# A change to a kernel

A Trainium2 kernel in raw Bass. Each change is traced through the code before it is run; then its result is given, and at the end why.

## The inputs

From the reference program:

~~~python
kernel_name = 'mk_xattn_ffn_d1_seqx_r4_842b16'
~~~

The reference program's inputs, by name, type and shape:

~~~text
x: float32 [8, 512, 256]
ctx_1024: float32 [8, 512, 256]
L0_xattn_wq: float32 [256, 256]
L0_xattn_bq: float32 [256]
L0_xattn_wk: float32 [256, 256]
L0_xattn_bk: float32 [256]
L0_xattn_wv: float32 [256, 256]
L0_xattn_bv: float32 [256]
L0_xattn_wo: float32 [256, 256]
L0_xattn_bo: float32 [256]
L0_ffn_Wg: float32 [256, 8]
L0_ffn_bg: float32 [8]
L0_ffn_W1: float32 [8, 256, 512]
L0_ffn_b1: float32 [8, 512]
L0_ffn_W2: float32 [8, 512, 256]
L0_ffn_b2: float32 [8, 256]
~~~

## The kernel

This version passes the check below. Parts that the changes do not touch are left out, as marked.

~~~python
from contextlib import ExitStack
import concourse.bass as bass
import concourse.mybir as mybir
from concourse.alu_op_type import AluOpType as ALU
ACT = mybir.ActivationFunctionType
AX = mybir.AxisListType
F32 = mybir.dt.float32
F32R = mybir.dt.float32r
BF16 = mybir.dt.bfloat16
I32 = mybir.dt.int32
P = 128
B, S, D = 8, 512, 256
H, DH = 16, 16
NT = S // P
DC = D // P
HPG = 4
NG = H // HPG
G = NG * B
HPF = P // DH
EPS = 1e-5
SCALE = DH ** -0.5
HALF = 64
PARTS = 3
# ... lines 24 to 42 stand in the diff
LAST_ROUTE_POST = {(3, 2): "softmax", (3, 3): "first", (3, 4): "second", (3, 5): "gates"}
SPLIT = {("K", 0): 0, ("Q", 0): 1, ("Q", 1): 2, ("K", 1): 3}
E, TOPK, HID = 8, 2, 512
HC = HID // P
TEMP, GATE_EPS = 5.0, 1e-9
TOKENS = B * S
CAP = TOKENS + P
ROWS = E * CAP + P
GATE0, TOKEN, ROW_W = D, D + E, D + E + 1
# ... lines 52 to 54 left out
AHEAD = 8
# ... lines 56 to 59 left out
class Chain:
    def __init__(self, eng, sem, length, n):
        self.eng, self.sem, self.length, self.base, self.k = eng, sem, length, length * n, 0
    def link(self, instruction):
        self.k += 1
        instruction.then_inc(self.sem, 1)
        self.eng.wait_ge(self.sem, self.base + self.k)
    def end(self):
        assert self.k == self.length, (self.k, self.length)
def units(i, g, p):
# ... lines 70 to 77 stand in the diff
        if 0 <= b < B and (g, p) in table:
            out.append((table[g, p], b))
    return out
# ... lines 81 to 96 left out
def build(nc, x, ctx_kv, wqT, bq, wkT, bk, wvT, bv, woT, bo, wg, bg, w1, b1, w2, b2, out):
    with ExitStack() as stack:
        def sb(name, shape, dt=F32):
            return stack.enter_context(nc.sbuf_tensor(name, shape, dt))
        def sem(name):
            return stack.enter_context(nc.semaphore(name))
# ... lines 103 to 109 left out
        before = sb("before", [P, P], BF16)
# ... lines 111 to 115 left out
        pad = sb("pad", [P, ROW_W])
        xg = sb("xg", [P, NT, ROW_W])
# ... lines 118 to 141 left out
        n_up = sb("n_up", [P, E], I32)
        n_sh = sb("n_sh", [P, E], I32)
        n_tiles = sb("n_tiles", [P, E])
# ... lines 145 to 153 stand in the diff
        rstd = sb("rstd", [P, NT])
        mhalf = sb("mhalf", [P, NT])
        stats2 = sb("stats2", [P, NT, 6])
# ... lines 157 to 159 left out
        with ExitStack() as attention:
            def att(name, shape, dt=F32):
                return attention.enter_context(nc.sbuf_tensor(name, shape, dt))
# ... lines 163 to 170 left out
            bk_sb = att("bk_sb", [P, DC])
            bv_sb = att("bv_sb", [P, D])
            qk32 = att("qk32", [P, 2, S])
            qk_hi = att("qk_hi", [P, 2, S], F32R)
            qk_lo = att("qk_lo", [P, 2, S], F32R)
            q_st = att("q_st", [P, H // 2, S], F32R)
            k_st = att("k_st", [P, H // 2, S], F32R)
            probs = att("probs", [P, NT, HPG, S])
# ... lines 179 to 187 stand in the diff
        w1_hi = sb("w1_hi", [P, E, DC, HID], F32R)
        w2_hi = sb("w2_hi", [P, E, HC, D], F32R)
        b1_sb = sb("b1_sb", [P, E, HID])
        b2_sb = sb("b2_sb", [P, E, D])
# ... lines 192 to 208 left out
        y_raw = sb("y_raw", [P, 2, D])
        y_sb = sb("y_sb", [P, RING, D])
        ring = [stack.enter_context(nc.psum_tensor(f"ring{n}", [P, 2, S], F32)) for n in range(RINGS)]
        ps_pv = stack.enter_context(nc.psum_tensor("ps_pv", [P, S], F32))
        ps_x = stack.enter_context(nc.psum_tensor("ps_x", [P, S], F32))
        ps_h = [ring[0][:, n, :] for n in range(2)]
        ps_ht = [ring[1][:, n, :] for n in range(2)]
        ps_y = [ring[2][:, n, :] for n in range(2)]
# ... lines 217 to 228 stand in the diff
        x_in = [sem(f"x_in{b}") for b in range(B)]
        kv_in, qk_weights_in = sem("kv_in"), sem("qk_weights_in")
        ones_set, ident_set, bq_scaled = sem("ones_set"), sem("ident_set"), sem("bq_scaled")
        ones_in = sem("ones_in")
        max_full, max_free = sem("max_full"), sem("max_free")
        st_full, exp_done = sem("st_full"), sem("exp_done")
        pv_done, o_out = sem("pv_done"), sem("o_out")
        split_done = sem("split_done")
        q_stored, k_stored = sem("q_stored"), sem("k_stored")
        stack_in = [sem(f"stack_in{g}") for g in range(NG)]
# ... lines 239 to 245 stand in the diff
        passed_dve, passed_pool, passed_sp = sem("passed_dve"), sem("passed_pool"), sem("passed_sp")
        ln2_chain, ln2_stats, rstd2_done, xg_done = sem("ln2_chain"), sem("ln2_stats"), sem("rstd2_done"), sem("xg_done")
# ... lines 248 to 266 left out
        def _(sp):
# ... lines 268 to 271 left out
            def load_kv(b):
                if b > 0:
                    sp.wait_ge(full["CT1"], b)
                sp.dma_start(kv[:], kv_tiles[:, b * NT:(b + 1) * NT, :]).then_inc(kv_in, 16)
            def load_stack(b, g):
                if b > 0:
                    sp.wait_ge(st_full, NP * (NG * (b - 1) + g + 1))
                    sp.wait_ge(max_full, NP * (NG * (b - 1) + g + 1))
                for dst, src, stored in ((k_st, k_dram, k_stored), (q_st, q_dram, q_stored)):
                    sp.wait_ge(stored, 16 * PARTS * (2 * b + g // 2 + 1))
                    settle(sp, passed_sp)
                    for h in range(2):
# ... lines 284 to 292 stand in the diff
                sp.wait_ge(split_done, 8 * b + 2 * (SPLIT[kind, f] + 1))
                settle(sp, passed_sp)
                for part, src in enumerate(order):
                    sp.dma_start(dram[bass.ds(b, 1), f, part * DH:(part + 1) * DH].rearrange("o d g r h s -> (o d g r h) s"),
                                 src[:, n, :].bitcast(F32)).then_inc(stored, 16)
# ... lines 298 to 307 stand in the diff
                sp.dma_start(out_tiles[:, b * NT:(b + 1) * NT, :],
                             x_all[:, b * NT:(b + 1) * NT, :]).then_inc(out_done, 16)
            def load_w2(e, last=False):
                sp.wait_ge(out_done, 16 * (e + 1))
                sp.wait_ge(xg_done, NT * (e + 1))
# ... lines 313 to 342 stand in the diff
            load_x(0)
            for w, src, bias, bsrc in ((wk_sb, wkT, bk_sb, bk), (wq_sb, wqT, bq_sb, bq)):
                sp.dma_start(w[:], src.rearrange("(c p) n -> p c n", p=P)).then_inc(qk_weights_in, 16)
                sp.dma_start(bias[:], bsrc.rearrange("(c p) -> p c", p=P), allow_slow_non_contiguous=True).then_inc(qk_weights_in, 16)
            for dst, src in ((wv_sb, wvT), (wo_sb, woT)):
                sp.dma_start(dst[:], src.rearrange("(c p) n -> p c n", p=P)).then_inc(weights_in, 16)
            sp.dma_start(wg_sb[:], wg.rearrange("(c p) e -> p c e", p=P)).then_inc(weights_in, 16)
            for dst, src in ((bg_sb, bg), (bv_sb, bv), (bo_sb, bo)):
                sp.dma_start(dst[:], src.partition_broadcast(P)).then_inc(weights_in, 16)
# ... lines 352 to 358 stand in the diff
            load_stack(0, 0)
            load_stack(0, 1)
            load_kv(1)
            store_parts("Q", 0, 1)
            store_parts("K", 0, 1)
            load_stack(0, 2)
            load_stack(0, 3)
            put_max(0, 0)
            load_x(2)
            sp.wait_ge(pool_const, 11)
# ... lines 369 to 374 stand in the diff
            sp.wait_ge(pv_done, NT * G)
            sp.dma_start(b1_sb[:], b1.rearrange("e h -> (e h)").partition_broadcast(P).rearrange("p (e h) -> p e h", e=E)).then_inc(b12_in, 16)
            sp.dma_start(b2_sb[:], b2.rearrange("e h -> (e h)").partition_broadcast(P).rearrange("p (e h) -> p e h", e=E)).then_inc(b12_in, 16)
            sp.wait_ge(pad_rows_done, 1)
            for e in range(E):
                row = sp.value_load(pad_rows[0:1, e:e + 1], min_val=0, max_val=ROWS - P)
                sp.dma_start(xs_dram[bass.ds(row, P), :], pad[:]).then_inc(padded, 16)
# ... lines 382 to 385 left out
            def load_rows(j):
                if j >= AHEAD:
                    sp.wait_ge(f_added[j % RING], added_by(j - AHEAD))
                row = sp.value_load(row_tab[0:1, j:j + 1], min_val=0, max_val=ROWS - P)
                sp.dma_start(xs[:, j % AHEAD, :], xs_dram[bass.ds(row, P), :]).then_inc(xs_in[j % AHEAD], 16)
            for j in range(TILES):
# ... lines 392 to 398 stand in the diff
            nc.gpsimd.memset(mhalf[:], -0.5).then_inc(pool_chain, 1)
            nc.gpsimd.memset(ident[:], 0.0).then_inc(pool_chain, 1)
            pool.wait_ge(pool_chain, 2)
            nc.gpsimd.affine_select(out=ident[:], in_=ident[:], compare_op=ALU.not_equal, fill=1.0, base=0,
                                    pattern=[[-1, P]], channel_multiplier=1).then_inc(ident_set, 1)
            nc.gpsimd.memset(v_aug[:], 0.0).then_inc(pool_chain, 1)
            pool.wait_ge(pool_chain, 3)
            nc.gpsimd.memset(v_aug[:, :, :, DH:DH + 1], 1.0).then_inc(pool_chain, 1)
            pool.wait_ge(pool_chain, 4)
# ... lines 408 to 420 left out
            nc.gpsimd.tensor_scalar(region[:], region[:], 8.0, None, ALU.mult).then_inc(pool_const, 1)
            nc.gpsimd.memset(pad[:, TOKEN:TOKEN + 1].bitcast(I32), NO_TOKEN).then_inc(pool_const, 1)
            def ln2(b):
                pool.wait_ge(ln2_stats, b + 1)
                nc.gpsimd.tensor_tensor(rstd2[:], veps2[:], mhalf[:], ALU.pow).then_inc(rstd2_done, 1)
                if b > 0:
                    pool.wait_ge(scattered, 16 * TOPK * NT * b)
                    pool.wait_ge(full["XG1"], b)
# ... lines 429 to 431 left out
                nc.gpsimd.tensor_copy(xg[:, :, TOKEN].bitcast(I32), token[:]).then_inc(token_chain, 1)
                if b < B - 1:
                    pool.wait_ge(rstd2_done, b + 1)
                    for t in range(NT):
                        nc.gpsimd.tensor_scalar(xg[:, t, 0:D], x_all[:, b * NT + t, :], mv2[:, t, 0:1], rstd2[:, t:t + 1],
                                                ALU.subtract, ALU.mult).then_inc(xg_done, 1)
                pool.wait_ge(token_chain, 2 * b + 1)
                nc.gpsimd.tensor_scalar(token[:], token[:], float(S), None, ALU.add).then_inc(token_chain, 1)
            def scatter(b):
# ... lines 441 to 443 left out
                for k in range(TOPK):
                    for t in range(NT):
                        pool.indirect_dma_start(out=xs_dram, out_offset=bass.IndirectOffsetOnAxis(ap=rows[:, k, t:t + 1], axis=0),
                                                in_=xg[:, t, :], in_offset=None).then_inc(scattered, 16)
            def ln(b):
                pool.wait_ge(stats_done, b + 1)
                nc.gpsimd.tensor_tensor(rstd[:], veps[:], mhalf[:], ALU.pow).then_inc(rstd_done, 1)
                if b > 0:
                    pool.wait_ge(rstd_done, b + 1)
                    pool.wait_ge(full["XT1"], b)
                    for t in range(NT):
                        nc.gpsimd.tensor_scalar(xn[:, t, :], x_all[:, b * NT + t, :], mv[:, t, 0:1], rstd[:, t:t + 1],
                                                ALU.subtract, ALU.mult).then_inc(xn_done, 1)
            def add_bo(b):
# ... lines 458 to 461 left out
                nc.gpsimd.tensor_tensor(xs, xs, bo_sb[:].unsqueeze(1).to_broadcast([P, NT, D]), ALU.add).then_inc(bo_added, 1)
            def split(kind, b, f):
                n, k = 1 if kind == "K" else 0, 8 * b + 2 * SPLIT[kind, f]
                for part in (("",) if (kind, f) == ("Q", 1) else ("a", "b")):
                    pool.wait_ge(done[f"{kind}{f}{part}"], b + 1)
                pool.wait_ge((q_stored, k_stored)[n], 16 * PARTS * (2 * b + f))
                settle(pool, passed_pool)
                nc.gpsimd.tensor_copy(qk_hi[:, n, :], qk32[:, n, :]).then_inc(split_done, 1)
                pool.wait_ge(split_done, k + 1)
                nc.gpsimd.tensor_tensor(qk_lo[:, n, :], qk32[:, n, :], qk_hi[:, n, :].bitcast(F32),
                                        ALU.subtract).then_inc(split_done, 1)
            def place_v(b, g):
                if b == 0 and g == 0:
                    pool.wait_ge(weights_in, 16 * 6)
                if g == 0:
                    pool.wait_ge(done["V0"], b + 1)
                    pool.wait_ge(done["V1"], b + 1)
                if b > 0:
                    pool.wait_ge(pv_done, NT * (NG * (b - 1) + g) + NT)
                settle(pool, passed_pool)
                heads = slice(HPG * DH * g, HPG * DH * (g + 1))
                nc.gpsimd.tensor_tensor(
                    v_aug[:, :, HPG * g:HPG * (g + 1), 0:DH],
                    v_flat[:, :, heads].rearrange("p t (h d) -> p t h d", d=DH),
                    bv_sb[:, heads].rearrange("p (h d) -> p h d", d=DH).unsqueeze(1).to_broadcast([P, NT, HPG, DH]),
                    ALU.add).then_inc(v_in, 1)
            def body(i):
                if i > 0:
# ... lines 490 to 506 stand in the diff
                    for g in range(3):
                        place_v(i + 1, g)
# ... lines 509 to 512 left out
            for g in range(NG):
# ... lines 514 to 540 left out
        def _(act):
# ... lines 542 to 544 left out
            def misc(name, b):
                kind = name[:2]
                act.wait_ge(full[name], b + 1)
                if kind == "XT" or kind == "CT":
                    if b > 0:
                        act.wait_ge(full["Q1" if kind == "XT" else "V1"], b)
                    dst = (xnT if kind == "XT" else kvT)[:, int(name[2]), :]
                    nc.scalar.copy(dst, ps_x[:]).then_inc(done[name], 1)
                elif name[0] == "V":
                    if b > 0:
                        act.wait_ge(v_in, NG * b)
                    nc.scalar.copy(v_flat[:, 2 * int(name[1]):2 * int(name[1]) + 2, :],
                                   ps_x[:].rearrange("p (t d) -> p t d", d=D)).then_inc(done[name], 1)
                elif name[0] in "QK":
                    f = int(name[1])
                    earlier = 8 * b + 2 * SPLIT[name[0], 0] + 2 if f else 8 * (b - 1) + 2 * SPLIT[name[0], 1] + 2
                    if earlier > 0:
                        act.wait_ge(split_done, earlier)
                    half = {"": slice(0, S), "a": slice(0, S // 2), "b": slice(S // 2, S)}[name[2:]]
                    if name[0] == "Q":
                        nc.scalar.activation(qk32[:, 0, half], ps_x[:, half], ACT.Identity, bias=bq_sb[:, f:f + 1],
                                             scale=SCALE).then_inc(done[name], 1)
                    else:
                        nc.scalar.activation(qk32[:, 1, half], ps_x[:, half], ACT.Identity,
# ... lines 569 to 592 stand in the diff
                    for p in range(NP):
                        kt, jp = divmod(p, 2)
                        act.wait_ge(st_full, NP * u + p + 1)
                        if jp == 0 and u > 0:
                            act.wait_ge(pv_done, NT * (u - 1) + kt + 1)
                        nc.scalar.activation(probs[:, kt, 2 * jp:2 * jp + 2, :], ring[st_op(u, p) % RINGS][:],
                                             ACT.Exp).then_inc(exp_done, 1)
                        if p == 0 and u > 0:
                            take_o(u - 1)
# ... lines 602 to 608 stand in the diff
            for name in ("CT0", "CT1", "K0a", "K0b", "XT0", "XT1", "Q0a", "Q0b", "Q1", "K1a", "K1b", "V0", "V1"):
                misc(name, 0)
            misc("MT", 0)
# ... lines 612 to 619 stand in the diff
            act.wait_ge(pv_done, NT * G)
            act.wait_ge(w2_in, 16 * (E - 1))
            for e in range(E // 2):
                high_w2(e)
            for name in ("XG0", "XG1"):
                misc(name, B - 1)
# ... lines 626 to 630 left out
            def high_xt(j):
# ... lines 632 to 634 left out
                nc.scalar.copy(xsT_hi[:, j % 2], ps_xt[j % 2][:, 0:DC * P].rearrange("p (c t) -> p c t", t=P)).then_inc(f_xt_hi, 1)
            def high_ht(j):
# ... lines 637 to 639 left out
                nc.scalar.copy(hT_hi[:, j % 2], ps_ht[j % 2].rearrange("p (c t) -> p c t", t=P)).then_inc(f_ht_hi, 1)
# ... lines 641 to 655 left out
        def _(dve):
            def reduce_max(v, p):
                kt, jp = divmod(p, 2)
# ... lines 659 to 665 stand in the diff
                    n = int(part[5])
                    if n == 0:
# ... lines 668 to 670 left out
                    last.then_inc(ln_chain, 1)
                elif part == "sums":
                    dve.wait_ge(ln_chain, 3 * b + 2)
# ... lines 674 to 678 left out
                    last.then_inc(ln_chain, 1)
                    dve.wait_ge(ln_chain, 3 * b + 3)
                    nc.vector.tensor_scalar(veps[:], mv[:, :, 1], EPS, None, ALU.add).then_inc(stats_done, 1)
            def apply_first():
                dve.wait_ge(rstd_done, 1)
# ... lines 684 to 705 stand in the diff
                elif name[:2] == "OP":
                    t = int(name[2])
                    dve.wait_ge(full[name], b + 1)
                    dve.wait_ge(bo_added, b + 1)
                    xs = x_all[:, b * NT + t, :]
                    nc.vector.tensor_tensor(xs, xs, ps_x[:, (t % 2) * D:(t % 2 + 1) * D], ALU.add).then_inc(done[name], 1)
            def ln2(part, b):
                if part[:5] == "stats":
                    n = int(part[5])
                    dve.wait_ge(done["OP1" if n == 0 else "OP3"], b + 1)
                    dve.wait_ge(done["OP0" if n == 0 else "OP2"], b + 1)
# ... lines 717 to 720 left out
                else:
                    dve.wait_ge(ln2_chain, 3 * b + 2)
                    if b > 0:
                        dve.wait_ge(xg_done, NT * b)
# ... lines 725 to 730 left out
            def apply_last(b):
                dve.wait_ge(rstd2_done, b + 1)
                dve.wait_ge(scattered, 16 * TOPK * NT * b)
                dve.wait_ge(full["XG1"], b)
                for t in range(NT):
                    nc.vector.tensor_scalar(xg[:, t, 0:D], x_all[:, b * NT + t, :], mv2[:, t, 0:1], rstd2[:, t:t + 1],
                                            ALU.subtract, ALU.mult).then_inc(xg_done, 1)
# ... lines 738 to 741 left out
            def route_logits(b):
                if not (isinstance(b, int) and b == 0):
                    dve.wait_ge(exp_out, b)
                dve.wait_ge(full["LG"], b + 1)
                nc.vector.tensor_tensor(lg[:], ps_x[:, 0:NT * E].rearrange("p (t e) -> p t e", e=E), over_tiles(bg_sb[:]),
                                        ALU.add).then_inc(done["LG"], 1)
                dve.wait_ge(done["LG"], b + 1)
# ... lines 749 to 793 left out
            def route_rows(b):
# ... lines 795 to 797 left out
                v.tensor_tensor(row_of[:], ps_x[:, 0:NT * E].rearrange("p (t e) -> p t e", e=E), over_tiles(region[:]),
                                ALU.add).then_inc(done["PX"], 1)
                dve.wait_ge(done["PX"], b + 1)
# ... lines 801 to 809 left out
            def split_first(kind, f):
                n, k = 1 if kind == "K" else 0, 2 * SPLIT[kind, f]
                for part in (("",) if (kind, f) == ("Q", 1) else ("a", "b")):
                    dve.wait_ge(done[f"{kind}{f}{part}"], 1)
# ... lines 814 to 819 left out
            def high_w1(e):
                dve.wait_ge(w1_in, 16 * E)
                dve.wait_ge(v_in, NG * B)
# ... lines 823 to 829 left out
            def body(i):
                last = i == B - 1
                for g in range(NG):
                    u = NG * i + g
                    for p in range(NP):
                        if last and g >= 2:
                            e, low = divmod(NP * (g - 2) + p, 2)
                            if low:
                                low_w1(e)
                            else:
# ... lines 840 to 847 stand in the diff
                        if i > 0 and (g, p) in (LAST_LN2 if last else LN2):
                            ln2((LAST_LN2 if last else LN2)[g, p], i - 1)
# ... lines 850 to 853 left out
            for part in ("stats0", "stats1", "sums"):
                ln(part, 0)
            apply_first()
            for part in ("stats0", "stats1", "sums"):
                ln(part, 1)
            for kind, f in SPLIT:
                split_first(kind, f)
            for v in range(2):
                for p in range(NP):
# ... lines 863 to 869 stand in the diff
            apply_last(B - 1)
            def low_w2(e):
# ... lines 872 to 881 left out
            dve.wait_ge(full["CN"], 1)
# ... lines 883 to 908 left out
            v.tensor_scalar(need[:], need_sh[:], 1.0, 16.0, ALU.max, ALU.mult).then_inc(need_done, 1)
# ... lines 910 to 928 left out
            def take_y(j, e):
# ... lines 930 to 937 left out
                v.tensor_scalar(y_sb[:, j % RING, :], y_raw[:, j % 2, :],
                                xs[:, j % AHEAD, bass.ds(e + GATE0, 1)], None, ALU.mult).then_inc(f_scaled, 1)
# ... lines 940 to 954 left out
        def _(pe):
            last = [None]
            def claim(name, value):
                if last[0] is not None:
                    pe.wait_ge(done[last[0][0]], last[0][1])
                last[0] = (name, value)
            def slot(n):
                held = occupant(n)
                if held is not None:
                    kind, u, p = held
                    pe.wait_ge(exp_done if kind == "ST" else max_free, NP * u + p + 1)
                return ring[n % RINGS]
            def score(v, p):
# ... lines 968 to 974 stand in the diff
                    mm = nc.tensor.matmul(ps[:, h, :], q_st[lo:lo + HALF, 2 * g + jp, kt * P:(kt + 1) * P],
                                          k_st[lo:lo + HALF, 2 * g + jp, :], start=True, stop=True)
                mm.then_inc(max_full, 1)
            def score_t(u, p):
# ... lines 979 to 985 stand in the diff
                    mm = nc.tensor.matmul(ps[:, h, :], k_st[lo:lo + HALF, 2 * g + jp, kt * P:(kt + 1) * P],
                                          q_st[lo:lo + HALF, 2 * g + jp, :], start=True, stop=True)
                mm.then_inc(st_full, 1)
            def pv(u, kt):
                b, g = divmod(u, NG)
                pe.wait_ge(exp_done, NP * u + 2 * (kt + 1))
                if kt == 0:
                    if u > 0:
                        pe.wait_ge(o_out, u)
                    pe.wait_ge(v_in, NG * b + g + 1)
                for j in range(HPG):
                    mm = nc.tensor.matmul(ps_pv[2 * DH * j:2 * DH * (j + 1), :], v_aug[:, kt, HPG * g + j, :],
                                          probs[:, kt, j, :], start=(kt == 0), stop=(kt == NT - 1))
                mm.then_inc(pv_done, 1)
            def misc(name, b):
# ... lines 1001 to 1017 stand in the diff
                    for t in range(NT):
                        mm = nc.tensor.transpose(ps_x[:, t * P:(t + 1) * P], src[:, t, c * P:(c + 1) * P], ident[:])
                    mm.then_inc(full[name], 1)
                elif name[0] in "QK":
                    f = int(name[1])
                    w, act_t, t_name = (wq_sb, xnT, "XT") if name[0] == "Q" else (wk_sb, kvT, "CT")
                    half = {"": slice(0, S), "a": slice(0, S // 2), "b": slice(S // 2, S)}[name[2:]]
                    claim(name, b + 1)
                    pe.wait_ge(done[t_name + "0"], b + 1)
                    pe.wait_ge(done[t_name + "1"], b + 1)
                    for c in range(DC):
                        mm = nc.tensor.matmul(ps_x[:, half], w[:, c, f * P:(f + 1) * P], act_t[:, c, half],
                                              start=(c == 0), stop=(c == DC - 1))
                    mm.then_inc(full[name], 1)
                elif name[0] == "V":
                    n = int(name[1])
                    claim(name, b + 1)
                    pe.wait_ge(done["CT1"], b + 1)
                    for h in range(2):
                        for c in range(DC):
                            t = 2 * n + h
                            mm = nc.tensor.matmul(ps_x[:, h * D:(h + 1) * D], kvT[:, c, t * P:(t + 1) * P],
                                                  wv_sb[:, c, :], start=(c == 0), stop=(c == DC - 1))
                    mm.then_inc(full[name], 1)
# ... lines 1042 to 1051 stand in the diff
                    claim(name, b + 1)
                    pe.wait_ge(done["XG0"], b + 1)
                    pe.wait_ge(done["XG1"], b + 1)
                    for t in range(NT):
                        for c in range(DC):
                            mm = nc.tensor.matmul(ps_x[:, t * E:(t + 1) * E], xgT[:, c, t * P:(t + 1) * P], wg_sb[:, c, :],
                                                  start=(c == 0), stop=(c == DC - 1))
                    mm.then_inc(full[name], 1)
                elif name == "PX":
                    claim(name, b + 1)
                    pe.wait_ge(chosen_done, b + 1)
                    for t in range(NT):
                        terms = [(before, chosen[:, t, :])] + [(ones_bf, chosen[:, r, :]) for r in range(t)] + [(ones_bf, seen[:])]
                        for n, (w, src) in enumerate(terms):
                            mm = nc.tensor.matmul(ps_x[:, t * E:(t + 1) * E], w[:], src, start=(n == 0), stop=(n == len(terms) - 1))
                    mm.then_inc(full[name], 1)
                elif name == "CN":
                    claim(name, 1)
                    pe.wait_ge(rows_done, B)
                    nc.tensor.matmul(ps_x[:, 0:E], ones_bf[:], seen[:], start=True, stop=True).then_inc(full[name], 1)
# ... lines 1072 to 1085 left out
            for name in ("CT0", "CT1", "K0a", "K0b", "XT0", "XT1", "Q0a", "Q0b", "Q1", "K1a", "K1b", "V0", "V1"):
# ... lines 1087 to 1090 left out
                misc(name, 0)
            for p in range(NP):
                score(0, p)
            misc("MT", 0)
            for p in range(NP):
                score(1, p)
            pe.wait_ge(ones_in, 32)
# ... lines 1098 to 1105 stand in the diff
                return pe.value_load(e_tab[0:1, bass.ds(j, 1)], min_val=0, max_val=E - 1)
            def turn_x(j):
                pe.wait_ge(xs_in[j % AHEAD], 16 * (j // AHEAD + 1))
                if j >= 2:
                    pe.wait_ge(f_xt_out, j - 1)
                for c in range(DC):
                    mm = nc.tensor.transpose(ps_xt[j % 2][:, c * P:(c + 1) * P], xs[:, j % AHEAD, c * P:(c + 1) * P], ident[:])
                mm.then_inc(f_xt, 1)
            def hidden(j, e):
# ... lines 1115 to 1118 left out
                for n, (x, w, c) in enumerate(terms):
                    mm = nc.tensor.matmul(ps_h[j % 2], x[:, j % 2, c, :], w[:, bass.ds(e, 1), c, :].rearrange("p o h -> p (o h)"),
                                          start=(n == 0), stop=(n == len(terms) - 1))
                mm.then_inc(f_h, 1)
            def turn_h(j):
# ... lines 1124 to 1126 left out
                for c in range(HC):
                    mm = nc.tensor.transpose(ps_ht[j % 2][:, c * P:(c + 1) * P], h_act[:, j % 2, c * P:(c + 1) * P], ident[:])
                mm.then_inc(f_ht, 1)
            def output(j, e):
# ... lines 1131 to 1134 left out
                for n, (h, w, c) in enumerate(terms):
                    mm = nc.tensor.matmul(ps_y[j % 2][:, 0:D], h[:, j % 2, c, :], w[:, bass.ds(e, 1), c, :].rearrange("p o d -> p (o d)"),
                                          start=(n == 0), stop=(n == len(terms) - 1))
                mm.then_inc(f_y, 1)
# ... lines 1139 to 1155 left out
def kernel(**inputs):
# ... lines 1157 to 1161 left out
    for name in INPUTS:
# ... lines 1163 to 1170 left out
        args.append(nc.dram_tensor(f"in_{name}", a.shape, mybir.dt.from_np(a.dtype), kind="ExternalInput").ap())
# ... lines 1172 to 1175 left out
~~~

## The check

Each version is built for the chip and then run in the instruction-level simulator with its race detector on. The run must end, and the outputs must be finite and agree with the reference within bounds. A version can fail by a data race, a semaphore race, a deadlock, NaN or inf, wrong values, a read of memory that it has not written, or a refusal by the build. The simulator fills memory that was never written with NaN and refuses most reads of bytes that still belong to an earlier tile.

## Change 1, to the kernel above

~~~diff
--- before.py
+++ after.py
@@ -24,19 +24,19 @@
 ROW_M = 3 * DH
 NP = NT * HPG // 2
 RINGS = 3
-PREP = {(0, 1): "K0a", (0, 3): "K0b", (0, 5): "Q0a", (0, 7): "Q0b", (2, 1): "Q1", (2, 3): "K1a", (2, 5): "K1b",
-        (2, 7): "V0", (3, 1): "V1"}
+PREP = {(0, 1): "K0a", (0, 2): "K0b", (0, 3): "Q0a", (0, 5): "Q0b", (1, 1): "Q1", (1, 3): "K1a", (1, 4): "K1b",
+        (2, 2): "V0", (2, 3): "V1"}
 NEXT = {(2, 4): "XT0", (2, 6): "XT1", (3, 4): "CT0", (3, 6): "CT1"}
 FIRST = {(0, 1): "CT0", (0, 2): "CT1", (0, 3): "K0a", (0, 4): "XT0", (0, 5): "K0b", (0, 6): "XT1", (0, 7): "Q0a", (1, 1): "Q0b",
-         (2, 1): "Q1", (2, 3): "K1a", (2, 5): "K1b", (2, 7): "V0", (3, 1): "V1"}
-POST = {(0, 4): "AT0", (0, 6): "AT1", (1, 3): "OP0", (1, 4): "OP1", (1, 5): "OP2", (1, 7): "OP3",
+         (1, 3): "Q1", (1, 5): "K1a", (1, 6): "K1b", (2, 2): "V0", (2, 3): "V1"}
+POST = {(1, 5): "OP0", (1, 6): "OP1", (1, 7): "OP2", (2, 1): "OP3",
         (3, 3): "XG0", (3, 5): "XG1", (3, 7): "LG"}
-LATE = {(1, 1): "PX"}
-LAST_POST = {(0, 4): "AT0", (0, 6): "AT1", (1, 1): "OP0", (1, 3): "OP1", (1, 4): "OP2", (1, 5): "OP3",
+LATE = {(1, 2): "PX"}
+LAST_POST = {(1, 1): "OP0", (1, 3): "OP1", (1, 4): "OP2", (1, 5): "OP3",
              (2, 5): "XG0", (2, 7): "XG1", (3, 1): "LG", (3, 6): "PX"}
 LAST_LATE = {(0, 7): "PX"}
 LN = {(0, 3): "stats0", (0, 5): "stats1", (0, 6): "sums"}
-LN2 = {(1, 5): "stats0", (2, 0): "stats1", (2, 1): "sums"}
+LN2 = {(2, 0): "stats0", (2, 2): "stats1", (2, 3): "sums"}
 LAST_LN2 = {(1, 4): "stats0", (1, 6): "stats1", (1, 7): "sums"}
 ROUTE = {(0, 1): "softmax", (0, 2): "first", (0, 4): "second", (0, 7): "gates"}
 LAST_ROUTE = {(0, 1): "softmax", (0, 2): "first", (0, 3): "second", (0, 4): "gates"}
@@ -70,8 +70,6 @@
     u, out = NG * i + g, []
     if p == 0 and u + 1 < G:
         out.append(("MT", u + 1))
-    if p == 2 and u > 0:
-        out.append(("OT", u - 1))
     last = i == B - 1
     for table, b in (((LAST_LATE if last else LATE), i - 2), ((LAST_POST if last else POST), i - 1),
                      ((FIRST if i == 0 else PREP), i + 1), (NEXT, i + 2)):
@@ -145,9 +143,7 @@
         ones_e = sb("ones_e", [P, E])
         ends = sb("ends", [P, E])
         ident = sb("ident", [P, P])
-        ones_row = sb("ones_row", [1, S])
-        negm = sb("negm", [P, 2, HPG, NT])
-        rden = sb("rden", [P, NT * HPG])
+        negm = sb("negm", [P, 2, 2, HPG // 2, NT])
         stats = sb("stats", [P, NT, 6])
         mv = sb("mv", [P, NT, 2])
         veps = sb("veps", [P, NT])
@@ -179,9 +175,10 @@
             v_flat = att("v_flat", [P, NT, D])
             v_aug = att("v_aug", [P, NT, H, 2 * DH])
             mT = att("mT", [HPG * NT, 2, P], F32R)
-            oT = att("oT", [P, S])
-            attn = att("attn", [P, NT, D])
-            attnT = att("attnT", [P, DC, S])
+            oT = att("oT", [P, 2, S])
+            numT = att("numT", [P, DC, S])
+            recT = att("recT", [P, DC, S])
+            den = att("den", [P, DC, 2 * DH])
             xgT = att("xgT", [P, DC, S])
             wo_sb = att("wo_sb", [P, DC, D])
             bo_sb = att("bo_sb", [P, D])
@@ -217,12 +214,14 @@
         ps_xt = [ps_pv, ps_x]
         q_dram = nc.dram_tensor("q_dram", (B, 2, PARTS * DH, 2, 2, 2, S), F32).ap()
         k_dram = nc.dram_tensor("k_dram", (B, 2, PARTS * DH, 2, 2, 2, S), F32).ap()
+        o_dram = nc.dram_tensor("o_dram", (2 * NG, P, S), F32).ap()
+        r_dram = nc.dram_tensor("r_dram", (DC, 2 * HPG, S), F32).ap()
         xs_dram = nc.dram_tensor("xs_dram", (ROWS, ROW_W), F32).ap()
         x_tiles = x.rearrange("(n p) d -> p n d", p=P)
         kv_tiles = ctx_kv.rearrange("(n p) d -> p n d", p=P)
         out_tiles = out.rearrange("(n p) d -> p n d", p=P)
-        names = ["XT0", "XT1", "CT0", "CT1", "K0a", "K0b", "Q0a", "Q0b", "Q1", "K1a", "K1b", "V0", "V1", "MT", "OT",
-                 "AT0", "AT1", "OP0", "OP1", "OP2", "OP3", "XG0", "XG1", "LG", "PX", "CN"]
+        names = ["XT0", "XT1", "CT0", "CT1", "K0a", "K0b", "Q0a", "Q0b", "Q1", "K1a", "K1b", "V0", "V1", "MT",
+                 "OP0", "OP1", "OP2", "OP3", "XG0", "XG1", "LG", "PX", "CN"]
         full = {n: sem(f"full_{n}") for n in names}
         done = {n: sem(f"done_{n}") for n in names}
         weights_in = sem("weights_in")
@@ -239,7 +238,12 @@
         m_in = [sem(f"m_in{g}") for g in range(NG)]
         v_in = sem("v_in")
         stats_done, rstd_done, xn_done = sem("stats_done"), sem("rstd_done"), sem("xn_done")
-        ln_chain, ot_chain, pool_chain = sem("ln_chain"), sem("ot_chain"), sem("pool_chain")
+        ln_chain, pool_chain = sem("ln_chain"), sem("pool_chain")
+        o_stored = [sem(f"o_stored{n}") for n in range(2)]
+        o_in = [sem(f"o_in{c}") for c in range(DC)]
+        den_in = [sem(f"den_in{n}") for n in range(2)]
+        recip_stored = [sem(f"recip_stored{c}") for c in range(DC)]
+        recip_done, attn_done = sem("recip_done"), sem("attn_done")
         bo_added = sem("bo_added")
         out_done = sem("out_done")
         pool_const = sem("pool_const")
@@ -284,9 +288,9 @@
                         sp.dma_start(dst[HALF * h:HALF * h + ROW_M, 2 * g:2 * g + 2, :].bitcast(F32),
                                      src[bass.ds(b, 1), g // 2, :, g % 2, :, h, :].rearrange("o d r s -> (o d) r s")
                                      ).then_inc(stack_in[g], 16)
-                        if dst is q_st and b > 0:
-                            sp.dma_start(q_st[HALF * h + ROW_M:HALF * h + ROW_M + 1, 2 * g:2 * g + 2, :].bitcast(F32).rearrange("o r (c d) -> o (r c) d", d=D),
-                                         pad[0:1, 0:D].unsqueeze(1).to_broadcast([1, 2 * S // D, D])).then_inc(stack_in[g], 16)
+                if b > 0:
+                    sp.dma_start(q_st[ROW_M::HALF, 2 * g:2 * g + 2, :].bitcast(F32).rearrange("o r (c d) -> o (r c) d", d=D),
+                                 pad[0:2, 0:D].unsqueeze(1).to_broadcast([2, 2 * S // D, D])).then_inc(stack_in[g], 16)
             def store_parts(kind, b, f):
                 n, dram, order, stored = ((1, k_dram, (qk_hi, qk_lo, qk_hi), k_stored) if kind == "K" else
                                           (0, q_dram, (qk_hi, qk_hi, qk_lo), q_stored))
@@ -298,10 +302,29 @@
             def put_max(b, g):
                 v = NG * b + g
                 sp.wait_ge(done["MT"], v + 1)
-                for j in range(HPG):
-                    row = HALF * (j % 2) + ROW_M
-                    sp.dma_start(q_st[row:row + 1, 2 * g + j // 2, :].bitcast(F32).rearrange("o (t q) -> o t q", q=P),
-                                 mT[NT * j:NT * (j + 1), v % 2, :].bitcast(F32)).then_inc(m_in[g], 16)
+                sp.dma_start(q_st[ROW_M::HALF, 2 * g:2 * g + 2, :].bitcast(F32),
+                             mT[:, v % 2, :].bitcast(F32)).then_inc(m_in[g], 16)
+            def put_o(u):
+                b, g = divmod(u, NG)
+                sp.wait_ge(o_out, u + 1)
+                sp.dma_start(o_dram[u % (2 * NG)], oT[:, u % 2, :]).then_inc(o_stored[u % 2], 16)
+                if b > 0:
+                    sp.wait_ge(recip_stored[g // 2], 16 * b)
+                lo = HALF * (g % 2)
+                sp.dma_start(den[lo:lo + HALF, g // 2, :], oT[DH::2 * DH, u % 2, :]).then_inc(den_in[g % 2], 16)
+            def put_recip(b, c):
+                sp.wait_ge(recip_done, DC * b + c + 1)
+                sp.dma_start(r_dram[c].rearrange("h (a s) -> (h a) s", a=DH), den[:, c, :]).then_inc(recip_stored[c], 16)
+            def fetch_o(b, c):
+                u = NG * b + 2 * c + 1
+                for w in (u - 1, u):
+                    sp.wait_ge(o_stored[w % 2], 16 * (w // 2 + 1))
+                if b > 0:
+                    sp.wait_ge(full["OP3"], b)
+                two = o_dram[(u - 1) % (2 * NG):(u - 1) % (2 * NG) + 2].rearrange("g (j n d) s -> n (g j) d s", n=2, d=DH)
+                sp.dma_start(numT[:, c, :], two[0]).then_inc(o_in[c], 16)
+                sp.wait_ge(recip_stored[c], 16 * (b + 1))
+                sp.dma_start(recT[:, c, :], r_dram[c].unsqueeze(1).to_broadcast([2 * HPG, DH, S])).then_inc(o_in[c], 16)
             def store_out(b):
                 for t in range(NT):
                     sp.wait_ge(done[f"OP{t}"], b + 1)
@@ -313,30 +336,42 @@
                 sp.dma_start(x_all[:, e * NT:(e + 1) * NT, :],
                              w2[bass.ds(e, 1)].rearrange("o (c p) d -> p (o c) d", p=P)).then_inc(w2_last if last else w2_in, 16)
             def body(i):
+                more = i + 1 < B
                 if i + 2 < B:
                     load_kv(i + 2)
                 if i + 3 < B:
                     load_x(i + 3)
+                put_max(i, 1)
                 if i > 0:
+                    put_o(NG * i - 1)
                     load_stack(i, 3)
-                put_max(i, 1)
-                if i + 1 < B:
+                    put_recip(i - 1, 1)
+                if more:
                     store_parts("K", i + 1, 0)
+                if i > 0:
+                    fetch_o(i - 1, 1)
+                if more:
                     store_parts("Q", i + 1, 0)
                 put_max(i, 2)
-                if i + 1 < B:
+                if more:
                     load_stack(i + 1, 0)
+                put_o(NG * i)
+                if more:
+                    store_parts("Q", i + 1, 1)
+                    store_parts("K", i + 1, 1)
                 load_w1(i)
-                if i + 1 < B:
+                put_max(i, 3)
+                if more:
                     load_stack(i + 1, 1)
-                put_max(i, 3)
+                put_o(NG * i + 1)
                 if i > 0:
                     store_out(i - 1)
-                if i + 1 < B:
-                    store_parts("Q", i + 1, 1)
-                    store_parts("K", i + 1, 1)
+                put_recip(i, 0)
+                fetch_o(i, 0)
+                if more:
+                    put_max(i + 1, 0)
                     load_stack(i + 1, 2)
-                    put_max(i + 1, 0)
+                put_o(NG * i + 2)
                 if i > 0:
                     load_w2(i - 1)
             load_kv(0)
@@ -352,7 +387,7 @@
             sp.wait_ge(ones_set, 4)
             for h in range(2):
                 row = HALF * h + ROW_M
-                sp.dma_start(k_st[row:row + 1, :, :].bitcast(F32), ones_row[:].unsqueeze(1).to_broadcast([1, H // 2, S])).then_inc(ones_in, 16)
+                sp.dma_start(k_st[row:row + 1, :, :].bitcast(F32), oT[0:1, 0, :].unsqueeze(1).to_broadcast([1, H // 2, S])).then_inc(ones_in, 16)
             load_x(1)
             store_parts("K", 0, 0)
             store_parts("Q", 0, 0)
@@ -369,6 +404,9 @@
             sp.dma_start(xs_dram[E * CAP:, :], pad[:]).then_inc(dummy_in, 16)
             for i in range(B):
                 body(i)
+            put_o(G - 1)
+            put_recip(B - 1, 1)
+            fetch_o(B - 1, 1)
             store_out(B - 1)
             load_w2(B - 1, last=True)
             sp.wait_ge(st_full, NP * G)
@@ -392,7 +430,7 @@
                 load_rows(j)
         @block.gpsimd
         def _(pool):
-            nc.gpsimd.memset(ones_row[:], 1.0).then_inc(ones_set, 1)
+            nc.gpsimd.memset(oT[0:1, 0, :], 1.0).then_inc(ones_set, 1)
             nc.gpsimd.memset(pad[:], 0.0).then_inc(ones_set, 1)
             for st in (q_st, k_st):
                 nc.gpsimd.memset(st[:].bitcast(F32), 0.0).then_inc(ones_set, 1)
@@ -490,17 +528,16 @@
                     place_v(i, 3)
                 if i + 1 < B:
                     split("K", i + 1, 0)
+                    split("Q", i + 1, 0)
                 if i + 2 < B:
                     ln(i + 2)
                 if i + 1 < B:
-                    split("Q", i + 1, 0)
+                    split("Q", i + 1, 1)
+                    split("K", i + 1, 1)
                 if i > 1:
                     scatter(i - 2)
                 if i > 0:
                     ln2(i - 1)
-                if i + 1 < B:
-                    split("Q", i + 1, 1)
-                    split("K", i + 1, 1)
                 if i + 2 < B:
                     add_bo(i + 2)
                 if i + 1 < B:
@@ -569,24 +606,23 @@
                                              bias=bk_sb[:, f:f + 1]).then_inc(done[name], 1)
                 elif kind == "MT":
                     if b >= 2:
-                        act.wait_ge(m_in[(b - 2) % NG], 64 * ((b - 2) // NG + 1))
+                        act.wait_ge(m_in[(b - 2) % NG], 16 * ((b - 2) // NG + 1))
                     nc.scalar.copy(mT[:, b % 2, :], ps_x[0:HPG * NT, 0:P]).then_inc(done["MT"], 1)
                 elif kind == "XG":
                     if b > 0:
                         act.wait_ge(full["LG"], b)
                     nc.scalar.copy(xgT[:, int(name[2]), :], ps_x[:]).then_inc(done[name], 1)
-                elif kind == "AT":
-                    if b > 0:
-                        act.wait_ge(full["OP3"], b)
-                    nc.scalar.copy(attnT[:, int(name[2]), :], ps_x[:]).then_inc(done[name], 1)
             def route_exp(b):
                 act.wait_ge(exp_in, b + 1)
                 nc.scalar.activation(ex[:], ld[:], ACT.Exp, scale=1.0 / TEMP).then_inc(exp_out, 1)
             def take_o(u):
                 act.wait_ge(pv_done, NT * (u + 1))
-                if u > 0:
-                    act.wait_ge(full["OT"], u)
-                nc.scalar.copy(oT[:], ps_pv[:]).then_inc(o_out, 1)
+                if u == 0:
+                    act.wait_ge(ones_in, 32)
+                if u >= 2:
+                    act.wait_ge(o_stored[u % 2], 16 * (u // 2))
+                    act.wait_ge(den_in[u % 2], 16 * (u // 2))
+                nc.scalar.copy(oT[:, u % 2, :], ps_pv[:]).then_inc(o_out, 1)
             def body(i):
                 for g in range(NG):
                     u = NG * i + g
@@ -602,7 +638,7 @@
                         if (g, p) == (0, 0) and i > 1:
                             route_exp(i - 2)
                         for name, b in units(i, g, p):
-                            if name not in ("OT", "PX", "LG") and name[:2] != "OP":
+                            if name not in ("PX", "LG") and name[:2] != "OP":
                                 misc(name, b)
                         if (g, p) == (3, 1) and i == B - 1:
                             route_exp(i - 1)
@@ -612,8 +648,6 @@
             for i in range(B):
                 body(i)
             take_o(G - 1)
-            for name in ("AT0", "AT1"):
-                misc(name, B - 1)
             def high_w2(e):
                 nc.scalar.copy(w2_hi[:, e], x_all[:, e * NT:(e + 1) * NT, :]).then_inc(w_hi_done, 1)
             act.wait_ge(st_full, NP * G)
@@ -659,7 +693,7 @@
                 dve.wait_ge(max_full, NP * v + p + 1)
                 if p == 0 and v >= 2:
                     dve.wait_ge(full["MT"], v - 1)
-                nc.vector.tensor_reduce(negm[:, v % 2, 2 * jp:2 * jp + 2, kt],
+                nc.vector.tensor_reduce(negm[:, v % 2, :, jp, kt],
                                         ring[mx_op(v, p) % RINGS][:], AX.X, ALU.max, negate=True).then_inc(max_free, 1)
             def ln(part, b):
                 if part[:5] == "stats":
@@ -684,22 +718,15 @@
                 for t in range(NT):
                     nc.vector.tensor_scalar(xn[:, t, :], x_all[:, t, :], mv[:, t, 0:1], rstd[:, t:t + 1],
                                             ALU.subtract, ALU.mult).then_inc(xn_done, 1)
+            def reciprocals(b, c):
+                for n in range(2):
+                    dve.wait_ge(den_in[n], 16 * (DC * b + c + 1))
+                nc.vector.reciprocal(den[:, c, :], den[:, c, :]).then_inc(recip_done, 1)
+            def normalise(b, c):
+                dve.wait_ge(o_in[c], 32 * (b + 1))
+                nc.vector.tensor_tensor(numT[:, c, :], numT[:, c, :], recT[:, c, :], ALU.mult).then_inc(attn_done, 1)
             def misc(name, b):
-                if name == "OT":
-                    bb, g = divmod(b, NG)
-                    dve.wait_ge(full["OT"], b + 1)
-                    if g == 0 and bb > 0:
-                        dve.wait_ge(full["AT1"], bb)
-                    o = ps_x[:].rearrange("p (t h e) -> p t h e", t=NT, h=HPG)
-                    c = Chain(dve, ot_chain, 1, b)
-                    c.link(nc.vector.reciprocal(rden[:].rearrange("p (t h) -> p t h", h=HPG), o[:, :, :, DH]))
-                    c.end()
-                    nc.vector.tensor_tensor(
-                        attn[:, :, HPG * DH * g:HPG * DH * (g + 1)].rearrange("p t (h d) -> p t h d", d=DH),
-                        o[:, :, :, 0:DH],
-                        rden[:].rearrange("p (t h) -> p t h", h=HPG).unsqueeze(3).to_broadcast([P, NT, HPG, DH]),
-                        ALU.mult).then_inc(done["OT"], 1)
-                elif name == "LG":
+                if name == "LG":
                     route_logits(b)
                 elif name == "PX":
                     route_rows(b)
@@ -840,8 +867,16 @@
                                 high_w1(e)
                         if u + 2 < G:
                             reduce_max(u + 2, p)
+                        if i > 0 and (g, p) == (0, 4):
+                            reciprocals(i - 1, 1)
+                        if i > 0 and (g, p) == (1, 1):
+                            normalise(i - 1, 1)
+                        if (g, p) == (2, 4):
+                            reciprocals(i, 0)
+                        if (g, p) == (3, 6):
+                            normalise(i, 0)
                         for name, b in units(i, g, p):
-                            if name in ("OT", "PX", "LG") or name[:2] == "OP":
+                            if name in ("PX", "LG") or name[:2] == "OP":
                                 misc(name, b)
                         if i + 2 < B and (g, p) in LN:
                             ln(LN[g, p], i + 2)
@@ -863,7 +898,9 @@
                     reduce_max(v, p)
             for i in range(B):
                 body(i)
-            for name, b in (("OT", G - 1), ("OP0", B - 1), ("OP1", B - 1), ("OP2", B - 1), ("OP3", B - 1)):
+            reciprocals(B - 1, 1)
+            normalise(B - 1, 1)
+            for name, b in (("OP0", B - 1), ("OP1", B - 1), ("OP2", B - 1), ("OP3", B - 1)):
                 misc(name, b)
             for part in ("stats0", "stats1", "sums"):
                 ln2(part, B - 1)
@@ -968,7 +1005,7 @@
                 b, g = divmod(v, NG)
                 kt, jp = divmod(p, 2)
                 if p == 0:
-                    pe.wait_ge(stack_in[g], 16 * (6 * b + 4))
+                    pe.wait_ge(stack_in[g], 16 * (5 * b + 4))
                 ps = slot(mx_op(v, p))
                 for h in range(2):
                     lo = HALF * h
@@ -979,7 +1016,7 @@
                 b, g = divmod(u, NG)
                 kt, jp = divmod(p, 2)
                 if p == 0:
-                    pe.wait_ge(m_in[g], 64 * (b + 1))
+                    pe.wait_ge(m_in[g], 16 * (b + 1))
                 ps = slot(st_op(u, p))
                 for h in range(2):
                     lo = HALF * h
@@ -1001,17 +1038,11 @@
                 if name == "MT":
                     claim("MT", b + 1)
                     pe.wait_ge(max_free, NP * (b + 1))
-                    nc.tensor.transpose(ps_x[0:HPG * NT, 0:P], negm[:, b % 2, :, :].rearrange("p h t -> p (h t)"),
+                    nc.tensor.transpose(ps_x[0:HPG * NT, 0:P], negm[:, b % 2].rearrange("p h j t -> p (h j t)"),
                                         ident[:]).then_inc(full["MT"], 1)
-                elif name == "OT":
-                    claim("OT", b + 1)
-                    pe.wait_ge(o_out, b + 1)
-                    for qt in range(NT):
-                        mm = nc.tensor.transpose(ps_x[:, qt * P:(qt + 1) * P], oT[:, qt * P:(qt + 1) * P], ident[:])
-                    mm.then_inc(full["OT"], 1)
-                elif name[:2] in ("XT", "CT", "AT", "XG"):
+                elif name[:2] in ("XT", "CT", "XG"):
                     src, ready = {"XT": (xn, (xn_done, NT * (b + 1))), "CT": (kv, (kv_in, 16 * (b + 1))),
-                                  "AT": (attn, (done["OT"], NG * (b + 1))), "XG": (xg, (xg_done, NT * (b + 1)))}[name[:2]]
+                                  "XG": (xg, (xg_done, NT * (b + 1)))}[name[:2]]
                     c = int(name[2])
                     claim(name, b + 1)
                     pe.wait_ge(*ready)
@@ -1042,10 +1073,9 @@
                 elif name[:2] == "OP":
                     t = int(name[2])
                     claim(name, b + 1)
-                    pe.wait_ge(done["AT0"], b + 1)
-                    pe.wait_ge(done["AT1"], b + 1)
+                    pe.wait_ge(attn_done, DC * (b + 1))
                     for c in range(DC):
-                        mm = nc.tensor.matmul(ps_x[:, (t % 2) * D:(t % 2 + 1) * D], attnT[:, c, t * P:(t + 1) * P],
+                        mm = nc.tensor.matmul(ps_x[:, (t % 2) * D:(t % 2 + 1) * D], numT[:, c, t * P:(t + 1) * P],
                                               wo_sb[:, c, :], start=(c == 0), stop=(c == DC - 1))
                     mm.then_inc(full[name], 1)
                 elif name == "LG":
@@ -1098,8 +1128,7 @@
             for i in range(B):
                 body(i)
             pv(G - 1, NT - 1)
-            misc("OT", G - 1)
-            for name in ("AT0", "AT1", "OP0", "OP1", "OP2", "OP3", "XG0", "XG1", "LG", "PX", "CN"):
+            for name in ("OP0", "OP1", "OP2", "OP3", "XG0", "XG1", "LG", "PX", "CN"):
                 misc(name, B - 1)
             pe.wait_ge(tab_done, 1)
             def expert_of(j):
~~~

### Trace

**Step 1. Hunks in order.**
- Tables: PREP, FIRST, POST, LATE, LAST_POST, LN2 move; the OT and AT units go.
- `negm` becomes [P,2,2,2,4]; `ones_row`, `rden` go.
- `oT` gets two slots; `attn`, `attnT` give way to `numT`, `recT`, `den`; `o_dram`, `r_dram` are new.
- Semaphores `o_stored`, `o_in`, `den_in`, `recip_stored` (two each), `recip_done`, `attn_done`.
- SP: one zeroing DMA per stack, one DMA in `put_max`, new `put_o`, `put_recip`, `fetch_o`; body reordered; the ones come from `oT`.
- Pool: the splits move ahead of `scatter` and `ln2`.
- ACT: MT threshold 64→16; `take_o` gets new waits.
- DVE: `reciprocals`, `normalise`.
- PE: stack 6b→5b, `m_in` 64→16, OP reads `numT` after `attn_done`.

**Step 2. Is the max row order still right?** `negm[:, v % 2, :, jp, kt]` takes [P,2] from the ring tile. The transpose gives row 8h+4jp+t. The destination `q_st[ROW_M::HALF, 2 * g:2 * g + 2, :]` is partitions 48 and 112; its flat index is 1024h+512jp+128t+q, and the source's is 128(8h+4jp+t)+q. They are equal. Both sides hold 2048 elements, and dim 0 carries the partitions on each. The old code paired [1,4,128] with [4,128], so differing shapes already built, though not with several partitions on both sides.

**Step 3. Counts.** `m_in[g]` gains 16 per batch, against 16*(b+1) in `score_t` and 16*((b-2)//NG+1) in MT. `stack_in[g]` gains four DMAs at b=0 and five afterwards: 64, 144, 224, against 16*(5b+4). They agree. The zero source is `pad[0:2, 0:D]` as [2,4,256], as is the target.

**Step 4. Layout of the output.** PV puts head j in rows 32j..32j+15 and its denominator in row 32j+16. `oT[DH::2 * DH]` is rows 16, 48, 80, 112. 4×512 elements go to 64×32 in `den`, partition lo+16j+s//32. `r_dram[c]`, seen as (h a) s, has h=4(g%2)+j. The broadcast gives `recT` partition 16h+d. `two[0]` keeps n=0, so partition 16(4g'+j)+d, the same channel order as `attnT`. For b=7, c=1, u=31: (u-1)%8=6, slice 6:8, in bounds. Rows 32j+17..31 are written too, since M is 32.

**Step 5. Is `oT` overwritten while DMAs read it?** u=0 waits `ones_in` 32, both reads of the ones. u=1 takes slot 1. u=2 waits `o_stored[0]`≥16 and `den_in[0]`≥16; u=31 waits 240 on both index-1 semaphores, the 15 earlier odd units. Each semaphore has one DMA outstanding, because the next `put_o` of that parity needs `o_out` from a `take_o` that waited for the last.

**Step 6. `den` and `r_dram`.** `put_o` of batch b waits `recip_stored[g // 2]`≥16b, so the old column has been read. `reciprocals(b, c)` waits 16*(2b+c+1) on both parities: 16 for (0,0), 256 for (7,1). Could `put_recip(b, c)` overwrite `r_dram[c]` under the previous broadcast read? It waits for a reciprocal which follows `normalise(b-1, c)` on DVE, and that waited `o_in[c]`≥32b. Ordered.

**Step 7. `o_dram`, `numT`, `recT`.** `put_o(u)` reuses the slot of u-8. For u=8, batch 0 must have been read: SP has passed `full["OP3"]`≥1 in `fetch_o(1, 0)`, and OP needed `attn_done`≥2, hence `o_in`. The read after write waits on `o_stored` for both units. `fetch_o(b, c)` waits `full["OP3"]`≥b, after PE's reads of `numT` and DVE's of `recT`. The second DMA waits `recip_stored[c]`≥16(b+1).

**Step 8. Removed waits.** OT made PE wait `o_out`; `pv` still waits `o_out`≥u at kt=0. At the end `ps_pv` becomes `ps_xt[0]`; the last OP waits `attn_done`≥16, which descends from `o_out`=32 through SP and DVE. The `full["AT1"]` and `full["OT"]` waits protected buffers that no longer exist or are covered in step 5.

**Step 9. Can SP's new order deadlock? Middle body i.** `put_max(i,1)` needs MT of unit 0. `put_o(4i-1)` needs `take_o` after p=0. DVE's reciprocal at (0,4) needs only that. `put_recip(i-1,1)` follows it; K0's store needs a split after (0,2); `fetch_o(i-1,1)` then serves `normalise` at (1,1). Q0 needs (0,5). `put_max(i,2)` and `put_o(4i)` need unit 1 p=0. Q1 and K1 need (1,1) and (1,4), with Pool's `ln(i+2)` needing only (0,6) and an earlier XT1. `put_max(i,3)` and `put_o(4i+1)` need unit 2 p=0, ahead of DVE's (2,4). `store_out(i-1)` needs (2,1). `put_recip(i,0)` and `fetch_o(i,0)` come before (3,6). `put_o(4i+2)` needs unit 3 p=0, and `take_o(4i+4)` comes later. No backward edge appears; the body of `load_w1` is left out.

**Step 10. First and last bodies.** Body 0 has Q0b at (1,1), Q1 at (1,3), K1b at (1,6); stack (1,1) is needed in unit 3. In body 7, OP0 at (1,1) needs `attn_done`≥14, whose last increment DVE makes at that same (1,1), after `reduce_max(31, 1)`. If PE issues OP0 before `score(31, 1)`, both stop. PE's body is left out. DVE and ACT both place `misc` after their ring work, so a matching PE order leaves no cycle, but no printed line settles it.

**Step 11. Moved tables.** LN2 `stats0` at (2,0) follows OP1 at (1,6); `stats1` at (2,2) follows OP3 at (2,1). PX at (1,2) follows "second" at (0,4). V0 at (2,2) makes ACT wait `v_in`≥NG(i+1), given by `place_v(i, 3)` at Pool's body start. Splits run K0, Q0, Q1, K1, as SPLIT counts. Each `qk_hi` rewrite waits for its stored count.

**Step 12. Legality and space.** The reciprocal and the product are fp32 in SBUF from partition 0. DMAs touch only SBUF and DRAM. Space: +2048+256−2048−64, about 192 bytes; the total cannot be formed. Semaphores grow by three. The MoE buffers over the tail of the attention space are loaded after `pad_rows_done`, behind the CN work.

**Step 13. Weighing.** No fault is established. The riskiest new accesses are `fetch_o`'s write into `numT`, closed by `sp.wait_ge(full["OP3"], b)`, and the tight (1,1) meeting in body 7, which rests on an unseen issue order. The forecast is a pass, with deadlock the main remaining risk.

Verdict before the run: it passes the check (chance of passing: 75 in 100).

### Result

The version passed the check. It also gave the right result on a Trainium2 chip.

## Why change 1 passed

A near version failed with a data race:

~~~text
RaceCondition: Single-core race (core 0)
WRITE(oT) without proper synchronization with prior op READ(oT) that updates den_in0 to 240, but this WRITE only waited on den_in0 >= 224. The prior op is SDMA packets on HWDGE queue of SP (qSPDynamicHW) engines 0,1,2,3 (#430 on engine 0).
Prior Instruction I-928 :  SP DMACopy wait:S[recip_stored0]>=112 out=[dt.float32@den_set:[[64, 64], [1, 1], [1, 32]]] in=[dt.float32@oT_set+16384:[[32768, 4], [32, 16], [1, 32]]] queue=qSPDynamicHW mode=Copy oob_is_err=True cce_op=AluOpType.bypass single_packet=False ant_dge_precooked=False  update:S[den_in0]+=16
[cut]
~~~

From that version to this one:

~~~diff
--- before.py
+++ after.py
@@ -622,4 +622,5 @@
                 if u >= 2:
                     act.wait_ge(o_stored[u % 2], 16 * (u // 2))
+                    act.wait_ge(den_in[u % 2], 16 * (u // 2))
                 nc.scalar.copy(oT[:, u % 2, :], ps_pv[:]).then_inc(o_out, 1)
             def body(i):
~~~

`take_o` copies PSUM into `oT[:, u % 2, :]`, and two SP DMAs in `put_o` read each slot: one to `o_dram`, then one from `oT[DH::2 * DH, u % 2, :]` into `den`. The slot is free only when both have finished. `act.wait_ge(den_in[u % 2], 16 * (u // 2))` covers the second.

The near version lacks only that line. Its message fits unit 28. The read waits `recip_stored0` >= 112 = 16*7, so b = 7. It starts at `oT` element 16384 = 16*1024, which is row 16, slot 0. It raises `den_in0` to 240 = 16*15, the fifteenth even unit. The blamed write is likely `take_o(30)`. The kept `o_stored[0]` wait of 240 covers only the DMA issued earlier, and other ordering proved `den_in0` only to 224. With the line, `take_o(30)` waits 16*15 = 240.

The deciding rule is in the code and the message: the engine that overwrites the slot must know each outstanding DMA read of it complete. The Trainium skill's DMA page adds that completion is not FIFO per issuing engine and that only the full count means all data landed. One `put_o` of a parity is in flight at a time, so the counts cannot mix.

The trace in hindsight. The forecast was right. Step 5 decided it: it named both waits for a reused `oT` slot and counted 240 for u=31; u=30 gives the same 240 on the index-0 semaphores, the value in the near version's message. 

Step 9 left out the body of `load_w1`. Step 10 rested on PE's unprinted issue order at (1,1) of body 7, and step 12 on unprinted code for the later buffers. The pass settles the deadlock doubt of step 10 and the build doubt of step 2 about several partitions on both sides; the right result on the chip supports the row order too.

To carry over. When a buffer slot gains a second DMA reader with its own semaphore, check that the next writer of the slot waits for each reader's count for the previous use; the completion of the DMA issued first says nothing about the second.
